# A change to a kernel

A Trainium2 kernel in raw Bass. Each change is traced through the code before it is run; then its result is given, and at the end why.

## The inputs

From the reference program:

~~~python
kernel_name = 'mk_cond_seq_d4_seqx_r4_2608f1'
~~~

The reference program's inputs, by name, type and shape:

~~~text
x: float32 [32, 64, 256]
cond_1024: float32 [32, 256]
mask_BxS_bf0: bool [32, 64]
L0_cond_w_adaln1: float32 [512, 256]
L0_cond_b_adaln1: float32 [512]
L0_cond_w_adaln2: float32 [512, 256]
L0_cond_b_adaln2: float32 [512]
L0_cond_wq: float32 [256, 256]
L0_cond_bq: float32 [256]
L0_cond_wk: float32 [256, 256]
L0_cond_bk: float32 [256]
L0_cond_wv: float32 [256, 256]
L0_cond_bv: float32 [256]
L0_cond_wo: float32 [256, 256]
L0_cond_bo: float32 [256]
L0_cond_w1: float32 [1024, 256]
L0_cond_b1: float32 [1024]
L0_cond_w2: float32 [256, 1024]
L0_cond_b2: float32 [256]
L1_cond_norm1_w: float32 [256]
L1_cond_norm1_b: float32 [256]
L1_cond_norm2_w: float32 [256]
L1_cond_norm2_b: float32 [256]
L1_cond_adaln1_W: float32 [256, 768]
L1_cond_adaln1_b: float32 [768]
L1_cond_adaln2_W: float32 [256, 768]
L1_cond_adaln2_b: float32 [768]
L1_cond_in_proj_W: float32 [256, 1024]
L1_cond_conv_w: float32 [512, 1, 4]
L1_cond_conv_b: float32 [512]
L1_cond_x_proj_W: float32 [512, 80]
L1_cond_dt_proj_W: float32 [16, 512]
L1_cond_dt_proj_b: float32 [512]
L1_cond_A_log: float32 [512, 32]
L1_cond_Dp: float32 [512]
L1_cond_out_proj_W: float32 [512, 256]
L1_cond_w1: float32 [256, 384]
L1_cond_w2: float32 [256, 384]
L1_cond_w3: float32 [384, 256]
L2_cond_Wqkv: float32 [256, 768]
L2_cond_Wproj: float32 [256, 256]
L2_cond_bproj: float32 [256]
L2_cond_W1: float32 [256, 1024]
L2_cond_b1: float32 [1024]
L2_cond_W2: float32 [1024, 256]
L2_cond_b2: float32 [256]
L2_cond_g1: float32 [256]
L2_cond_be1: float32 [256]
L2_cond_g2: float32 [256]
L2_cond_be2: float32 [256]
L2_cond_Wada: float32 [256, 1536]
L2_cond_bada: float32 [1536]
L3_cond_adaln_mamba_w: float32 [256, 768]
L3_cond_adaln_mamba_b: float32 [768]
L3_cond_adaln_mlp_w: float32 [256, 768]
L3_cond_adaln_mlp_b: float32 [768]
L3_cond_mlp_w1: float32 [256, 512]
L3_cond_mlp_w2: float32 [256, 512]
L3_cond_mlp_w3: float32 [512, 256]
L3_cond_fwd_in_w: float32 [256, 1024]
L3_cond_fwd_xproj_w: float32 [512, 640]
L3_cond_fwd_dt_bias: float32 [512]
L3_cond_fwd_A_log: float32 [512, 64]
L3_cond_fwd_D: float32 [512]
L3_cond_fwd_out_w: float32 [512, 256]
L3_cond_bwd_in_w: float32 [256, 1024]
L3_cond_bwd_xproj_w: float32 [512, 640]
L3_cond_bwd_dt_bias: float32 [512]
L3_cond_bwd_A_log: float32 [512, 64]
L3_cond_bwd_D: float32 [512]
L3_cond_bwd_out_w: float32 [512, 256]
~~~

## The kernel

This version passes the check below. Parts that the changes do not touch are left out, as marked.

~~~python
from contextlib import ExitStack
import numpy as np
import concourse.bass as bass
from concourse import mybir
P = 128
D = 256
KC = D // P
BATCH, SEQ = 32, 64
TOKENS = BATCH * SEQ
T = 512
NBLK = TOKENS // T
BB = T // SEQ
PAIRS = BB // 2
TT = T // P
HEADS, HD = 16, 16
HPC = P // HD
MLP = 1024
DI = 512
DC = DI // P
UN = 4
PAIRED = 1
SINGLE = DC - PAIRED
Y_ORDER = [*range(PAIRED, DC), *range(PAIRED)]
ACT_TILES = 2
BASE = 8
CREDIT = 16
EPS = 1e-5
VECTORS = [
    ("L0_cond_b_adaln1", 4), ("L0_cond_b_adaln2", 4), ("L0_cond_bq", 2), ("L0_cond_bk", 2),
    ("L0_cond_bv", 2), ("L0_cond_bo", 2), ("L0_cond_b1", 8), ("L0_cond_b2", 2),
    ("L1_cond_norm1_w", 2), ("L1_cond_norm1_b", 2), ("L1_cond_norm2_w", 2), ("L1_cond_norm2_b", 2),
    ("L1_cond_adaln1_b", 6), ("L1_cond_adaln2_b", 6), ("L1_cond_conv_b", 4),
    ("L1_cond_dt_proj_b", 4), ("L1_cond_Dp", 4),
    ("L2_cond_bproj", 2), ("L2_cond_b1", 8), ("L2_cond_b2", 2), ("L2_cond_g1", 2),
    ("L2_cond_be1", 2), ("L2_cond_g2", 2), ("L2_cond_be2", 2), ("L2_cond_bada", 12),
    ("L3_cond_adaln_mamba_b", 6), ("L3_cond_adaln_mlp_b", 6),
# ... lines 37 to 42 left out
VCONV = _at
NVEC = _at + 16
SITES = [
# ... lines 46 to 58 left out
SCALE, SHIFT, GATE = range(3)
ATTN = {
# ... lines 61 to 64 left out
MAMBA = {
    1: dict(states=32, conv=True, hidden=3, dirs=("", ""), rank=16),
    3: dict(states=64, conv=False, hidden=4, dirs=("fwd_", "bwd_"), rank=None),
}
class Steps:
    def __init__(self, semaphore, names):
        self.semaphore, self.names, self.next = semaphore, names, 0
        self.place = {n: i + 1 for i, n in enumerate(names)}
        assert len(self.place) == len(names)
    def sem(self, name):
        assert self.names[self.next] == name, (self.names[self.next], name)
        self.next += 1
        return self.semaphore
    def count(self, block, name):
        return block * len(self.names) + (BASE + self.place[name])
    def previous(self, block, name):
        ahead = len(self.names) - self.place[name]
        assert ahead < BASE
        return block * len(self.names) + (BASE - ahead)
    def lead(self, name):
        return self.place[name]
    def before(self, block):
        return block * len(self.names) + BASE
def norm_steps(name):
    return [[f"{name}_mean", f"{name}_var"], [f"{name}_square", f"{name}_rstd"], [f"{name}_centred", f"{name}_h"]]
ACT_NORMS = ["next_square", "next_rstd", "ln2_square", "ln2_rstd"]
DVE_NORMS = ["ln2_centred", "next_h", "ln2_h"]
def attention_steps():
# ... lines 93 to 105 left out
    dve += ["end0", "end1"]
    return pe, act, dve, pool
def mamba_steps(cfg):
    pe, act, dve = [], [], []
    for d in range(2):
        if d == 0:
            pe += [f"in{d}_{j}" for j in range(2 * DC)]
        elif not cfg["conv"]:
            pe += [f"in{d}_{j}" for j in range(DC, 2 * DC)]
        if d == 0 or not cfg["conv"]:
            act += [f"in{d}_{j}" for j in range(2 * DC)]
        if cfg["conv"]:
# ... lines 118 to 124 left out
        dve += [f"y{d}_{j}" for j in Y_ORDER]
        if d == 0 and not cfg["conv"]:
            pe += [f"in1_{j}" for j in range(DC)]
        if d == 1:
            pe += ["next_mean"]
            dve += ["next_centred"]
        if d == 1 or not cfg["conv"]:
            pe += [f"out{d}_{j}" for j in range(KC)]
            dve += [f"x{d}_{j}" for j in range(KC)]
    pe += ["next_var", "ln2_mean", "ln2_var"]
    act += ACT_NORMS
    dve += DVE_NORMS
    for j in range(cfg["hidden"]):
        pe += [f"gate{j}", f"up{j}"]
        act += [f"silu{j}"]
        dve += [f"glu{j}"]
    pe += ["down0", "down1"]
    dve += ["end0", "end1"]
    return pe, act, dve, []
def build(nc, a, out, c_rows):
    f32, bf16, u8 = mybir.dt.float32, mybir.dt.bfloat16, mybir.dt.uint8
    ALU, ACT, AX = mybir.AluOpType, mybir.ActivationFunctionType, mybir.AxisListType
    ds = bass.ds
    ctx = ExitStack()
    with ctx:
        def sb(name, shape, dt=f32):
            return ctx.enter_context(nc.sbuf_tensor(name, shape, dt))
        def sem(name):
            return ctx.enter_context(nc.semaphore(name))
        X = sb("x_stream", [P, KC, TOKENS])
        MOD = sb("modulation", [P, len(SITES), 3, KC, BATCH])
        VEC = sb("vectors", [P, NVEC])
        ZERO = sb("zero_col", [P, 1])
        EPSC = sb("eps_col", [P, 1])
        ONEC = sb("one_col", [P, 1])
        COND = sb("cond", [P, KC, BATCH])
        CSILU = sb("cond_silu", [P, KC, BATCH])
        IDENT = sb("ident", [P, P])
        MEAN = sb("mean_weights", [P, P])
        HMASK = sb("head_mask", [P, HPC])
        CAUSAL = sb("causal_add", [P, SEQ])
        KEYADD = sb("key_mask_add", [P, BATCH // 2, SEQ])
        KEYU8 = sb("key_mask", [P, BATCH // 2, SEQ], u8)
        ZROW = sb("zero_block", [P, T], bf16)
        IDB = sb("ident_bf", [P, P], bf16)
        A1 = sb("decay1", [P, DC, 32])
        A3 = sb("decay3", [P, 2, DC, 64])
        WA = sb("weights_a", [P, 6144])
        WC = sb("weights_c", [P, 15360])
        WORK = sb("work", [P, 21504])
        PS = ctx.enter_context(nc.psum_tensor("psum", [P, 8, T], f32))
        def region(base, at, *dims):
            n = int(np.prod(dims))
            v = base[:, at:at + n]
            if len(dims) == 1:
                return v
            names = "abcd"[:len(dims)]
            return v.rearrange(f"p ({' '.join(names)}) -> p {' '.join(names)}",
                               **{k: s for k, s in zip(names[1:], dims[1:])})
        H = H1 = sb("normed1", [P, KC, T])
        H2 = region(WORK, 0, KC, T)
        Q = region(WORK, 1024, KC, T)
        KF = region(WORK, 2048, KC, T)
        KBD = region(WORK, 3072, 2, KC, 2, HPC * SEQ)
        VBD = WORK[:, 7168:9216].rearrange("p (b h r d) -> p b h r d", b=BB, h=HEADS // 2, r=2)
        S = region(WORK, 14336, PAIRS, HEADS, SEQ)
        PT = region(WORK, 11264, 2, HEADS // 2, P)
        AO = region(WORK, 13312, KC, T)
        G = region(WORK, 14336, MLP // P, T)
        XC_A = region(WORK, 18432, KC, T)
        SQ_A = region(WORK, 19456, KC, T)
        RSTD_A = region(WORK, 20480, T)
        LN_A = (XC_A, SQ_A, RSTD_A)
        NEXT_A = (region(WORK, 3072, KC, T), region(WORK, 4096, KC, T), region(WORK, 5120, T))
        TMP_A = region(WORK, 20992, T)
        Z = region(WORK, 1024, DC, T)
        XS = region(WORK, 3072, DC, T)
        DT = region(WORK, 5120, DC, T)
        DTXT = region(WORK, 7168, TT, DI)
        UT = region(WORK, 9216, 2, TT, DI)
        DA = region(WORK, 13312, DC, T)
        HB = region(WORK, 15360, DC, T)
        PR = region(WORK, 17408, DC, T)
        BT = region(WORK, 19456, TT, 64)
        CROW = WORK[0:64, 19712:20224]
        CB = {1: region(WC, 11776, 2, 2, T), 3: region(WA, 512, 2, 2, T)}
        XC_M, SQ_M = region(WORK, 9216, KC, T), region(WORK, 10240, KC, T)
        RSTD_M, TMP_M = region(WORK, 11264, T), region(WORK, 11776, T)
        LN_M = (XC_M, SQ_M, RSTD_M)
        NEXT_M = (region(WORK, 7168, KC, T), region(WORK, 8192, KC, T), region(WORK, 12288, T))
        PR2 = {1: region(WC, 11264, PAIRED, T), 3: region(WA, 0, PAIRED, T)}
        SOFT = PR
        SG = region(WORK, 13312, 4, T)
        GLU = region(WORK, 15360, 4, T)
        XPRE = region(WC, 6656, DC, T)
        YS = region(WC, 8704, DC, T)
        DTR = region(WC, 10752, T)
        mx = sb("row_max", [P, HEADS])
        sm = sb("row_sum", [P, HEADS])
        mx2 = sb("row_max2", [P, HEADS])
        WQKVO = region(WA, 0, KC, 4 * D)
        W1A, W2A = region(WA, 2048, KC, MLP), region(WA, 4096, MLP // P, D)
        W1 = dict(inp=region(WC, 0, KC, 2 * DI), rank=region(WC, 2048, DC, 16), B=region(WC, 2112, DC, 32),
                  C=region(WC, 2240, DC, 32),
                  dt=region(WC, 2624, 1, 512), out=region(WC, 3136, DC, D))
        WM1 = dict(w1=region(WC, 4160, KC, 384), w2=region(WC, 4928, KC, 384), w3=region(WC, 5696, 3, D))
        W3 = [dict(inp=region(WC, o, KC, 2 * DI), dt=region(WC, o + 2048, DC, DI), B=region(WC, o + 4096, DC, 64),
                   C=region(WC, o + 4352, DC, 64),
                   out=region(WC, o + 5120, DC, D)) for o in (0, 6144)]
        WM3 = dict(w1=region(WC, 12288, KC, 512), w2=region(WC, 13312, KC, 512), w3=region(WC, 14336, 4, D))
        ADA, at = {}, 0
        for s in SITES:
            if s["w"] not in ADA:
                n = a[s["w"]].shape[1]
                ADA[s["w"]] = region(WC, at, KC, n)
                at += KC * n
        NADA = len(ADA)
        def vec(name, c):
            return ZERO[:, 0:1] if name is None else VEC[:, VCOL[name] + c:VCOL[name] + c + 1]
        dma_small, dma_ada, dma_x, dma_out = sem("dma_small"), sem("dma_ada"), sem("dma_x"), sem("dma_out")
        dma_w = [sem(f"dma_weights{l}") for l in range(4)]
# ... lines 246 to 255 left out
        for l in range(4):
            lists = attention_steps() if l in ATTN else mamba_steps(MAMBA[l])
            steps.append({e: Steps(sem(f"{e}_steps{l}"), n)
                          for e, n in zip(("pe", "act", "dve", "pool"), lists)})
        crow_out = {l: sem(f"crow_out{l}") for l in MAMBA}
        c_loaded = {l: [sem(f"c_loaded{l}_slot{s}") for s in range(2)] for l in MAMBA}
        scan_sems = {l: {n: sem(f"{n}{l}") for n in (
            "scaled_act",
            "scaled_dve",
            "input_ready",
            "decay_ready",
            "state_ready",
            "prod_ready",
            "sum_done",
            "pair_added",
            "pair_summed",
        )} for l in MAMBA}
        NSMALL = 9
        block = ctx.enter_context(nc.Block())
        @block.sync
        def _(sp):
            def load(dst, src, s):
                sp.dma_start(dst, src).then_inc(s, 16)
            kp = "(k p) n -> p k n"
            load(COND[:, :, :], a["cond_t"].rearrange(kp, p=P), dma_small)
            load(VEC[:, :], a["vectors"], dma_small)
# ... lines 282 to 297 left out
            load(W2A, a["L0_cond_w2"].rearrange(kp, p=P), dma_w[0])
            sp.wait_ge(rank_zeroed, 1)
            xp = a["L1_cond_x_proj_W"].rearrange(kp, p=P)
            load(W1["inp"], a["L1_cond_in_proj_W"].rearrange(kp, p=P), dma_w[1])
# ... lines 302 to 306 left out
            for n in ("w1", "w2", "w3"):
                load(WM1[n], a[f"L1_cond_{n}"].rearrange(kp, p=P), dma_w[1])
            sp.wait_ge(steps[0]["dve"].semaphore, steps[0]["dve"].before(NBLK))
            load(WQKVO[:, :, 0:3 * D], a["L2_cond_Wqkv"].rearrange(kp, p=P), dma_w[2])
            load(WQKVO[:, :, 3 * D:4 * D], a["L2_cond_Wproj"].rearrange(kp, p=P), dma_w[2])
            load(W1A, a["L2_cond_W1"].rearrange(kp, p=P), dma_w[2])
            load(W2A, a["L2_cond_W2"].rearrange(kp, p=P), dma_w[2])
            def spread_c(l, b, d):
                N, ss = MAMBA[l]["states"], scan_sems[l]
                r = b * 2 + d
                sp.wait_ge(steps[l]["dve"].semaphore, steps[l]["dve"].count(b, f"C{d}"))
                sp.dma_start(c_rows[d, 0:N, :], CROW[0:N, :]).then_inc(crow_out[l], 16)
                with sp.Fori(0, N // UN) as i:
                    sp.wait_ge(crow_out[l], r * 16 + 16)
                    for s in range(2):
                        sp.wait_ge(ss["prod_ready"], (r * N + i * UN + 2 * s - 2) * DC + CREDIT)
                        sp.dma_start(CB[l][:, s, :, :],
                                     c_rows[d, ds(i * UN + 2 * s, 2), :].unsqueeze(0).broadcast_to([P, 2, T])
                                     ).then_inc(c_loaded[l][s], 16)
            with sp.Fori(0, NBLK) as b:
                for d in range(2):
                    spread_c(1, b, d)
            sp.wait_ge(steps[1]["dve"].semaphore, steps[1]["dve"].before(NBLK))
            for w, pre in zip(W3, ("fwd_", "bwd_")):
                xp = a[f"L3_cond_{pre}xproj_w"].rearrange(kp, p=P)
                load(w["inp"], a[f"L3_cond_{pre}in_w"].rearrange(kp, p=P), dma_w[3])
                load(w["dt"], xp[:, :, 0:DI], dma_w[3])
                load(w["B"], xp[:, :, DI:DI + 64], dma_w[3])
                load(w["C"], xp[:, :, DI + 64:DI + 128], dma_w[3])
                load(w["out"], a[f"L3_cond_{pre}out_w"].rearrange(kp, p=P), dma_w[3])
            for n in ("w1", "w2", "w3"):
                load(WM3[n], a[f"L3_cond_mlp_{n}"].rearrange(kp, p=P), dma_w[3])
            with sp.Fori(0, NBLK) as b:
                for d in range(2):
                    spread_c(3, b, d)
                sp.wait_ge(steps[3]["dve"].semaphore, steps[3]["dve"].count(b, "end1"))
                sp.dma_start(out.rearrange(kp, p=P)[:, :, ds(b * T, T)], X[:, :, ds(b * T, T)]).then_inc(dma_out, 16)
            sp.wait_ge(dma_out, 16 * NBLK)
        NW = [6, 9, 4, 2 * 5 + 3]
        @block.tensor
        def _(pe):
# ... lines 348 to 351 left out
            for i, s in enumerate(SITES):
                for kind, first in enumerate((s["scale"], s["shift"], s["gate"])):
                    if first is None:
                        continue
                    for c in range(KC):
                        o = ((i * 3 + kind) * KC + c) * BATCH
                        for k in range(KC):
                            last = nc.tensor.matmul(
                                flat[:, o:o + BATCH], ADA[s["w"]][:, k, (first + c) * P:(first + c + 1) * P],
                                (CSILU if s["silu"] else COND)[:, k, :], start=(k == 0), stop=(k == KC - 1))
            last.then_inc(mods_psum, 1)
            pe.wait_ge(const_ready, 3)
            pe.wait_ge(dma_x, 16 * NBLK)
            for l in range(4):
                st = steps[l]
                mine = st["pe"]
                pe.sem_inc(mine.semaphore, BASE)
                if l in MAMBA:
                    for n in ("input_ready", "sum_done", "pair_summed"):
# ... lines 371 to 376 left out
                def average(bank, moving, done):
                    for k in range(KC):
                        last = nc.tensor.matmul(PS[:, bank, :], MEAN[:, :], moving[k],
                                                start=(k == 0), stop=(k == KC - 1))
                    last.then_inc(done, 1)
                LN, NEXT = (LN_A, NEXT_A) if l in ATTN else (LN_M, NEXT_M)
# ... lines 383 to 386 left out
                with pe.Fori(0, NBLK) as b:
                    def after(engine, name):
                        pe.wait_ge(st[engine].semaphore, st[engine].count(b, name))
                    pe.wait_ge(st["dve"].semaphore, st["dve"].previous(b, "next_h"))
                    def next_mean(bank):
                        nxt = ((b + 1) % NBLK) * T
                        average(bank, [X[:, k, ds(nxt, T)] for k in range(KC)], mine.sem("next_mean"))
                    def norms(bank, next_bank, ready):
                        after("act", "next_square")
                        average(next_bank + 1, [NEXT[1][:, k, :] for k in range(KC)], mine.sem("next_var"))
                        after("dve", ready)
                        average(bank, [X[:, k, ds(b * T, T)] for k in range(KC)], mine.sem("ln2_mean"))
                        after("act", "ln2_square")
                        average(bank + 1, [LN[1][:, k, :] for k in range(KC)], mine.sem("ln2_var"))
                    def linear(name, psum, weights, moving, chunks):
                        for k in range(chunks):
                            last = nc.tensor.matmul(psum, weights[k], moving[k],
                                                    start=(k == 0), stop=(k == chunks - 1))
                        last.then_inc(mine.sem(name), 1)
# ... lines 406 to 426 left out
                        def score(p):
                            after("pool", f"kbd{p}")
                            if p >= 2:
                                after("dve", f"sub{p - 2}")
                            for c in range(KC):
                                for r in range(2):
                                    o = (2 * p + r) * SEQ
                                    last = nc.tensor.matmul(
                                        PS[64 * r:64 * r + 64, 2 * (p % 2) + c, :], Q[:, c, o:o + SEQ],
                                        KBD[:, p % 2, c, r, :], start=True, stop=True)
                            last.then_inc(mine.sem(f"score{p}"), 1)
# ... lines 438 to 489 left out
                    N = cfg["states"]
                    hs = [H1[:, k, :] for k in range(KC)]
                    h2 = [H2[:, k, :] for k in range(KC)]
                    def project_in(d, chunks):
                        for j in chunks:
                            linear(f"in{d}_{j}", PS[:, (4 + j) % 8, :],
                                   [(W1 if l == 1 else W3[d])["inp"][:, k, j * P:(j + 1) * P] for k in range(KC)],
                                   hs, KC)
                    for d in range(2):
# ... lines 499 to 508 left out
                        if cfg["conv"]:
# ... lines 510 to 516 left out
                            for j in range(DC):
                                nc.tensor.matmul(PS[:, 4 + j, :], w["dt"][:, 0, j * P:(j + 1) * P], DTR,
                                                 start=True, stop=True).then_inc(mine.sem(f"dt{d}_{j}"), 1)
                        else:
                            after("act", f"in{d}_{DC - 1}")
                            for j in range(DC):
# ... lines 523 to 532 left out
                        for j in range(DC):
                            if j % 2 == 0:
                                after("dve", f"dtx{d}_{j // 2}")
                            for t in range(TT):
                                last = nc.tensor.transpose(PS[:, 4 + t, j * P:(j + 1) * P],
                                                           HB[:, j, t * P:(t + 1) * P], IDENT[:, :])
                        last.then_inc(mine.sem(f"dtx{d}"), 1)
                        runc = (b * 2 + d) * (N * DC) + CREDIT
                        run_act = (b * 2 + d) * (N * ACT_TILES) + CREDIT
                        run_dve = (b * 2 + d) * (N * (TT - ACT_TILES)) + CREDIT
                        run_pair = (b * 2 + d) * (N // 2 * PAIRED) + CREDIT
                        after("act", f"dtx{d}")
                        after("dve", f"dtxt{d}")
                        for j in range(DC):
                            nc.tensor.matmul(PS[:, j, :], IDB[:, :], ZROW[:, :], start=True, stop=False)
                        def transpose_input(n, j, parity):
                            if j == 0:
                                pe.wait_ge(ss["scaled_act"], run_act + (n + 1) * ACT_TILES)
                                pe.wait_ge(ss["scaled_dve"], run_dve + (n + 1) * (TT - ACT_TILES))
                            pe.wait_ge(ss["state_ready"], runc + n * DC + (j + 1 - DC))
                            for t in range(TT):
                                last = nc.tensor.transpose(PS[:, 4 + j, t * P:(t + 1) * P],
                                                           UT[:, parity, t, j * P:(j + 1) * P], IDENT[:, :])
                            last.then_inc(ss["input_ready"], 1)
                        def add_up(n, j, final):
                            pe.wait_ge(ss["prod_ready"], runc + n * DC + (j + 1))
                            nc.tensor.matmul(PS[:, j, :], IDENT[:, :], PR[:, j, :], start=False,
                                             stop=final).then_inc(ss["sum_done"], 1)
                        def add_up_pair(pair, j, final):
                            pe.wait_ge(ss["pair_added"], run_pair + pair * PAIRED + (j + 1))
                            nc.tensor.matmul(PS[:, j, :], IDENT[:, :], PR2[l][:, j, :], start=False,
                                             stop=final).then_inc(ss["pair_summed"], 1)
                        for j in range(DC):
                            transpose_input(0, j, 0)
                        def states(i, final):
                            for k in range(UN):
                                n = i * UN + k
                                more = not (final and k == UN - 1)
                                for j in range(DC):
                                    if more:
                                        transpose_input(n + 1, j, (k + 1) % 2)
                                    if j >= PAIRED:
                                        add_up(n, j, not more)
                                if k % 2:
                                    for j in range(PAIRED):
                                        add_up_pair(i * (UN // 2) + k // 2, j, not more)
                        with pe.Fori(0, N // UN - 1) as i:
                            states(i, False)
                        states(N // UN - 1, True)
                        pe.wait_ge(ss["state_ready"], runc + N * DC)
                        if d == 1:
                            next_mean(6)
                        elif not cfg["conv"]:
                            project_in(1, range(DC))
                        if d == 1 or not cfg["conv"]:
                            last = [None] * KC
                            for k in Y_ORDER:
                                after("dve", f"y{d}_{k}")
                                for c in range(KC):
                                    last[c] = nc.tensor.matmul(PS[:, 2 + 2 * d + c, :], w["out"][:, k, c * P:(c + 1) * P],
                                                               HB[:, k, :], start=(k == Y_ORDER[0]),
                                                               stop=(k == Y_ORDER[-1]))
                            for c in range(KC):
                                last[c].then_inc(mine.sem(f"out{d}_{c}"), 1)
                    m = WM1 if l == 1 else WM3
                    norms(0, 6, "x1_1")
                    after("dve", "ln2_h")
# ... lines 600 to 611 left out
        def _(act):
            f = nc.scalar.activation
            EXP_LN, GELU, SILU = 6, 10, 18
            def tables(which):
                act.add_instruction(mybir.InstLoadActFuncSet(
                    name=nc.get_next_instruction_name(), engine=act.engine, act_func_set_id=which, ins=[], outs=[]))
# ... lines 618 to 624 left out
            for l in range(4):
                st = steps[l]
                mine = st["act"]
                act.sem_inc(mine.semaphore, BASE)
                if l in MAMBA:
                    ss = scan_sems[l]
                    for n in ("scaled_act", "decay_ready"):
                        act.sem_inc(ss[n], CREDIT)
                def square(xc, sq, done):
                    f(sq, xc, ACT.Square).then_inc(done, 1)
                def rsqrt(bank, rstd, done):
                    f(rstd, PS[:, bank, :], ACT.Ln, bias=EPSC[:, 0:1])
                    act.drain()
                    f(rstd, rstd, ACT.Exp, scale=-0.5).then_inc(done, 1)
                LN, NEXT = (LN_A, NEXT_A) if l in ATTN else (LN_M, NEXT_M)
# ... lines 640 to 647 left out
                with act.Fori(0, NBLK) as b:
                    def after(engine, name):
                        act.wait_ge(st[engine].semaphore, st[engine].count(b, name))
                    def norms(bank, next_bank):
                        after("dve", "next_centred")
                        square(NEXT[0], NEXT[1], mine.sem("next_square"))
                        after("pe", "next_var")
                        rsqrt(next_bank + 1, NEXT[2], mine.sem("next_rstd"))
                        after("dve", "ln2_centred")
                        square(LN[0], LN[1], mine.sem("ln2_square"))
                        after("pe", "ln2_var")
                        rsqrt(bank + 1, LN[2], mine.sem("ln2_rstd"))
# ... lines 660 to 675 left out
                        def exps(p):
                            after("dve", f"sub{p}")
                            f(S[:, p, :, :], S[:, p, :, :], ACT.Exp).then_inc(mine.sem(f"exp{p}"), 1)
# ... lines 679 to 700 left out
                    N = cfg["states"]
                    for d in range(2):
# ... lines 703 to 745 left out
                        with act.Fori(0, N // UN) as i:
                            for k in range(UN):
                                n = i * UN + k
                                act.wait_ge(ss["input_ready"], runc + n * DC - DC)
                                for t in range(ACT_TILES):
                                    f(UT[:, k % 2, t, :], DTXT[:, t, :], ACT.Copy,
                                      scale=BT[:, t, ds(n, 1)]).then_inc(ss["scaled_act"], 1)
                                for j in range(DC):
                                    act.wait_ge(ss["state_ready"], runc + n * DC + (j + 1 - DC))
                                    seqs = DA[:, j, :].rearrange("p (b s) -> p b s", s=SEQ)
                                    dts = DT[:, j, :].rearrange("p (b s) -> p b s", s=SEQ)
# ... lines 757 to 764 left out
        def _(dve):
# ... lines 766 to 772 left out
            v.tensor_copy(IDB[:, :], IDENT[:, :])
            v.tensor_scalar(KEYADD[:, :, :], KEYU8[:, :, :], -3e38, 10.0, ALU.mult, ALU.mult).then_inc(const_ready, 1)
            dve.wait_ge(decay_exp, 1)
            v.tensor_scalar(A1[:, :, :], A1[:, :, :], -1.0, None, ALU.mult)
            v.tensor_scalar(A3[:, :, :, :], A3[:, :, :, :], -1.0, None, ALU.mult)
            dve.wait_ge(mods_psum, 1)
            flat = PS[:, 0:3, :].rearrange("p b n -> p (b n)")
            for i, s in enumerate(SITES):
                for kind, first in enumerate((s["scale"], s["shift"], s["gate"])):
                    if first is not None:
                        o = (i * 3 + kind) * KC * BATCH
                        c = VCOL[s["b"]] + first
# ... lines 785 to 791 left out
            for i, s in enumerate(SITES):
                if s["norm"]:
                    wcol, bcol = (VEC[:, VCOL[n]:VCOL[n] + KC].unsqueeze(2).broadcast_to([P, KC, BATCH])
                                  for n in s["norm"])
                    v.tensor_tensor(TMP_A[:, 0:KC * BATCH].rearrange("p (c n) -> p c n", c=KC),
                                    MOD[:, i, SCALE, :, :], bcol, ALU.mult)
                    dve.drain()
                    v.tensor_tensor(MOD[:, i, SHIFT, :, :], MOD[:, i, SHIFT, :, :],
                                    TMP_A[:, 0:KC * BATCH].rearrange("p (c n) -> p c n", c=KC), ALU.add)
                    v.tensor_tensor(MOD[:, i, SCALE, :, :], MOD[:, i, SCALE, :, :], wcol, ALU.mult)
                    dve.drain()
            v.tensor_copy(ZERO[:, :], ZERO[:, :]).then_inc(mods_ready, 1)
            for l in range(4):
                st = steps[l]
                mine = st["dve"]
                if l in MAMBA:
                    for n in ("scaled_dve", "state_ready", "pair_added"):
                        dve.sem_inc(scan_sems[l][n], CREDIT)
                if l == 0:
                    dve.wait_ge(dma_x, 16 * NBLK)
                def seqs(ap):
                    return ap.rearrange("p (b s) -> p b s", s=SEQ)
                def modulation(site, kind, c, b):
                    return MOD[:, site, kind, c, ds(b * BB, BB)].unsqueeze(2).broadcast_to([P, BB, SEQ])
                def centre(bank, xc, b, done):
                    for c in range(KC):
                        last = v.tensor_tensor(xc[:, c, :], X[:, c, ds(b * T, T)], PS[:, bank, :], ALU.subtract)
                    last.then_inc(done, 1)
                def scale_norm(site, xc, h, b):
                    for c in range(KC):
                        v.tensor_tensor(seqs(h[:, c, :]), seqs(xc[:, c, :]), modulation(site, SCALE, c, b), ALU.mult)
                def modulate(site, rstd, h, b, done):
                    for c in range(KC):
                        v.tensor_tensor(h[:, c, :], h[:, c, :], rstd, ALU.mult)
                    dve.drain()
                    for c in range(KC):
                        last = v.tensor_tensor(seqs(h[:, c, :]), seqs(h[:, c, :]), modulation(site, SHIFT, c, b),
                                               ALU.add)
                    last.then_inc(done, 1)
                LN, NEXT = (LN_A, NEXT_A) if l in ATTN else (LN_M, NEXT_M)
# ... lines 832 to 840 left out
                dve.drain()
                dve.sem_inc(mine.semaphore, BASE)
                with dve.Fori(0, NBLK) as b:
                    def after(engine, name):
                        dve.wait_ge(st[engine].semaphore, st[engine].count(b, name))
                    def xblk(c):
                        return X[:, c, ds(b * T, T)]
                    def mod(site, kind, c):
                        return modulation(site, kind, c, b)
                    nxt = (b + 1) % NBLK
                    def next_centre(bank):
                        after("pe", "next_mean")
                        centre(bank, NEXT[0], nxt, mine.sem("next_centred"))
                        dve.drain()
                        scale_norm(2 * l, NEXT[0], H1, nxt)
                    def norms(bank):
                        after("pe", "ln2_mean")
                        centre(bank, LN[0], b, mine.sem("ln2_centred"))
                        dve.drain()
                        scale_norm(2 * l + 1, LN[0], H2, b)
                        after("act", "next_rstd")
                        modulate(2 * l, NEXT[2], H1, nxt, mine.sem("next_h"))
                        after("act", "ln2_rstd")
                        modulate(2 * l + 1, LN[2], H2, b, mine.sem("ln2_h"))
                    def residual(name, c, bank, bias, site, tmp):
                        if site is None:
                            v.scalar_tensor_tensor(out=xblk(c), in0=PS[:, bank, :], scalar=bias, in1=xblk(c),
                                                   op0=ALU.add, op1=ALU.add).then_inc(mine.sem(name), 1)
                            return
                        v.scalar_tensor_tensor(out=seqs(tmp), in0=seqs(PS[:, bank, :]), scalar=bias,
                                               in1=mod(site, GATE, c), op0=ALU.add, op1=ALU.mult)
                        dve.drain()
                        v.tensor_tensor(xblk(c), xblk(c), tmp, ALU.add).then_inc(mine.sem(name), 1)
                        dve.drain()
                    if l in ATTN:
# ... lines 876 to 890 left out
                        def normalise(p):
                            s = S[:, p, :, :]
                            after("act", f"exp{p}")
                            v.reduce_sum(sm[:, :], s, AX.X)
                            dve.drain()
                            v.reciprocal(mx2[:, :], sm[:, :])
                            dve.drain()
                            v.tensor_tensor(s, s, mx2[:, :].unsqueeze(2).broadcast_to([P, HEADS, SEQ]),
                                            ALU.mult).then_inc(mine.sem(f"norm{p}"), 1)
                            dve.drain()
                        dve.drain()
# ... lines 902 to 917 left out
                    N = cfg["states"]
                    for d in range(2):
# ... lines 920 to 922 left out
                        if cfg["conv"]:
                            if d == 1:
                                dve.drain()
                            for tap in range(3, -1, -1):
                                shift = 3 - tap
                                for j in range(DC):
# ... lines 929 to 931 left out
                                    wt = VEC[:, col:col + 1]
                                    src, dst = seqs(XPRE[:, j, :]), seqs(HB[:, j, :])
                                    if shift == 0:
                                        last = v.tensor_scalar(HB[:, j, :], XPRE[:, j, :], wt, None, ALU.mult)
                                        continue
                                    to, fr = (slice(shift, SEQ), slice(0, SEQ - shift))
                                    if d == 1:
                                        to, fr = fr, to
                                    last = v.scalar_tensor_tensor(out=dst[:, :, to], in0=src[:, :, fr], scalar=wt,
                                                                  in1=dst[:, :, to], op0=ALU.mult, op1=ALU.add)
                                    if shift == 3:
                                        last.then_inc(mine.sem(f"conv{d}_{j}"), 1)
# ... lines 944 to 951 left out
                        for h in range(2):
# ... lines 953 to 955 left out
                            dve.drain()
                            v.tensor_tensor(HB[:, two, :], DT[:, two, :], XS[:, two, :],
                                            ALU.mult).then_inc(mine.sem(f"dtx{d}_{h}"), 1)
                        first = 0 if d == 0 else SEQ - 1
                        v.memset(DA.rearrange("p j (b s) -> p (j b) s", s=SEQ)[:, :, first:first + 1], 0.0)
                        dve.drain()
                        after("pe", f"dtx{d}")
                        for t in range(ACT_TILES, TT):
                            last = v.tensor_copy(DTXT[:, t, :], PS[:, 4 + t, :])
                        last.then_inc(mine.sem(f"dtxt{d}"), 1)
                        dve.drain()
                        after("act", f"B{d}")
                        runc = (b * 2 + d) * (N * DC) + CREDIT
                        def scale_input(n, parity):
                            dve.wait_ge(ss["input_ready"], runc + n * DC - DC)
                            for t in range(ACT_TILES, TT):
                                v.tensor_scalar(UT[:, parity, t, :], DTXT[:, t, :], BT[:, t, ds(n, 1)], None,
                                                ALU.mult).then_inc(ss["scaled_dve"], 1)
                        def states(i, final):
                            for k in range(UN):
                                n = i * UN + k
                                for j in range(DC):
                                    dve.wait_ge(ss["input_ready"], runc + n * DC + (j + 1))
                                    dve.wait_ge(ss["decay_ready"], runc + n * DC + (j + 1))
                                    dve.wait_ge(ss["prod_ready"], runc + n * DC + (j + 1 - DC))
                                    step = slice(None, None, -1) if d else slice(None)
                                    v.tensor_tensor_scan(HB[:, j, step], DA[:, j, step], PS[:, 4 + j, step],
                                                         0.0, ALU.mult, ALU.add).then_inc(ss["state_ready"], 1)
                                    if j == 0 and not (final and k == UN - 1):
                                        scale_input(n + 1, (k + 1) % 2)
                                    if k % 2 and 0 <= j - (DC - PAIRED) < PAIRED:
                                        add_pair(n, j - (DC - PAIRED))
                        def add_pair(n, j):
                            dve.wait_ge(ss["prod_ready"], runc + n * DC + (j + 1))
                            v.tensor_tensor(PR2[l][:, j, :], PR2[l][:, j, :], PR[:, j, :],
                                            ALU.add).then_inc(ss["pair_added"], 1)
                        scale_input(0, 0)
                        with dve.Fori(0, N // UN - 1) as i:
                            states(i, False)
                        states(N // UN - 1, True)
                        into = YS if l == 1 and d == 0 else HB
                        dve.drain()
                        for j in Y_ORDER:
                            if j == PAIRED:
                                dve.wait_ge(ss["sum_done"], (b * 2 + d) * (N * SINGLE) + (CREDIT + N * SINGLE))
                            elif j == 0:
                                dve.wait_ge(ss["pair_summed"],
                                            (b * 2 + d) * (N // 2 * PAIRED) + (CREDIT + N // 2 * PAIRED))
                            last = v.scalar_tensor_tensor(out=into[:, j, :], in0=XS[:, j, :], scalar=vec(skip, j),
                                                          in1=PS[:, j, :], op0=ALU.mult, op1=ALU.add)
                            if l == 1 and d == 0:
                                last.then_inc(mine.sem(f"y{d}_{j}"), 1)
                        dve.drain()
                        if l == 1 and d == 0:
                            continue
                        if l == 1:
                            for j in range(DC):
                                v.tensor_tensor(HB[:, j, :], HB[:, j, :], YS[:, j, :], ALU.add)
                            dve.drain()
                        for j in Y_ORDER:
                            v.tensor_tensor(HB[:, j, :], HB[:, j, :], Z[:, j, :],
                                            ALU.mult).then_inc(mine.sem(f"y{d}_{j}"), 1)
                        if d == 1:
                            next_centre(6)
# ... lines 1020 to 1023 left out
                    for j in range(cfg["hidden"]):
                        after("pe", f"up{j}")
                        after("act", f"silu{j}")
                        v.tensor_tensor(GLU[:, j, :], SG[:, j, :], PS[:, 2 * j + 1, :],
                                        ALU.mult).then_inc(mine.sem(f"glu{j}"), 1)
                    for c in range(KC):
                        after("pe", f"down{c}")
# ... lines 1031 to 1033 left out
        def _(pool):
# ... lines 1035 to 1042 left out
            pool.sem_inc(const_ready, 1)
            pool.wait_ge(mods_psum, 1)
            g.memset(W1["dt"], 0.0)
            g.memset(DTR, 0.0)
            pool.drain()
            pool.sem_inc(rank_zeroed, 1)
            for l in range(4):
                st = steps[l]
                mine = st["pool"]
                pool.sem_inc(mine.semaphore, BASE)
                if l == 2:
                    pool.wait_ge(steps[1]["dve"].semaphore, steps[1]["dve"].before(NBLK))
                    g.memset(VBD, 0.0).then_inc(vbd_zeroed, 1)
                if l in MAMBA:
                    pool.sem_inc(scan_sems[l]["prod_ready"], CREDIT)
                with pool.Fori(0, NBLK) as b:
                    if l in ATTN:
                        pool.wait_ge(st["act"].semaphore, st["act"].count(b, "k1"))
                        for p in range(PAIRS):
                            if p >= 2:
                                pool.wait_ge(st["pe"].semaphore, st["pe"].count(b, f"score{p - 2}"))
                            for c in range(KC):
                                for r in range(2):
                                    o = (2 * p + r) * SEQ
                                    last = g.tensor_tensor(
                                        KBD[:, p % 2, c, r, :].rearrange("p (h m) -> p h m", m=SEQ),
                                        KF[:, c, o:o + SEQ].unsqueeze(1).broadcast_to([P, HPC, SEQ]),
                                        HMASK[:, :].unsqueeze(2).broadcast_to([P, HPC, SEQ]), ALU.mult)
                            last.then_inc(mine.sem(f"kbd{p}"), 1)
                        continue
                    cfg, ss = MAMBA[l], scan_sems[l]
                    N = cfg["states"]
                    for d in range(2):
                        run_c = (b * 2 + d) * (N // UN * 16) + 16
                        runc = (b * 2 + d) * (N * DC) + CREDIT
                        run_single = (b * 2 + d) * (N * SINGLE) + CREDIT
                        run_pair = (b * 2 + d) * (N // 2 * PAIRED) + CREDIT
                        with pool.Fori(0, N // UN) as i:
                            for k in range(UN):
                                n = i * UN + k
                                if k % 2 == 0:
                                    pool.wait_ge(c_loaded[l][k // 2], run_c + i * 16)
                                for j in range(DC):
                                    pool.wait_ge(ss["state_ready"], runc + n * DC + (j + 1))
                                    into = PR[:, j, :]
                                    if j >= PAIRED:
                                        pool.wait_ge(ss["sum_done"], run_single + n * SINGLE + (j + 1 - DC))
                                    elif k % 2 == 0:
                                        pool.wait_ge(ss["pair_added"],
                                                     run_pair + (i * (UN // 2) + k // 2) * PAIRED + (j + 1 - PAIRED))
                                    else:
                                        pool.wait_ge(ss["pair_summed"],
                                                     run_pair + (i * (UN // 2) + k // 2) * PAIRED + (j + 1 - PAIRED))
                                        into = PR2[l][:, j, :]
                                    g.tensor_tensor(into, HB[:, j, :], CB[l][:, k // 2, k % 2, :],
                                                    ALU.mult).then_inc(ss["prod_ready"], 1)
_TRANSPOSED = ("L0_cond_w_adaln1", "L0_cond_w_adaln2", "L0_cond_wq", "L0_cond_wk", "L0_cond_wv",
               "L0_cond_wo", "L0_cond_w1", "L0_cond_w2")
_PLAIN = ("L1_cond_adaln1_W", "L1_cond_adaln2_W", "L1_cond_in_proj_W", "L1_cond_x_proj_W", "L1_cond_dt_proj_W",
# ... lines 1102 to 1106 left out
def kernel(**inputs):
# ... lines 1108 to 1122 left out
    for name, value in laid.items():
        value = np.ascontiguousarray(value)
        feeds[f"in_{name}"] = value
        aps[name] = nc.dram_tensor(f"in_{name}", value.shape, mybir.dt.from_np(value.dtype), kind="ExternalInput").ap()
    out = nc.dram_tensor("out_t", (D, TOKENS), mybir.dt.float32, kind="ExternalOutput").ap()
    c_rows = nc.dram_tensor("c_rows", (2, 64, T), mybir.dt.float32, kind="Internal").ap()
# ... lines 1129 to 1132 left out
~~~

## The check

Each version is built for the chip and then run in the instruction-level simulator with its race detector on. The run must end, and the outputs must be finite and agree with the reference within bounds. A version can fail by a data race, a semaphore race, a deadlock, NaN or inf, wrong values, a read of memory that it has not written, or a refusal by the build. The simulator fills memory that was never written with NaN and refuses most reads of bytes that still belong to an earlier tile.

## Change 1, to the kernel above

~~~diff
--- before.py
+++ after.py
@@ -18,10 +18,11 @@
 DI = 512
 DC = DI // P
 UN = 4
-PAIRED = 1
+PAIRED = 2
 SINGLE = DC - PAIRED
+VECTOR_PRODUCTS = 1
 Y_ORDER = [*range(PAIRED, DC), *range(PAIRED)]
-ACT_TILES = 2
+ACT_TILES = 3
 BASE = 8
 CREDIT = 16
 EPS = 1e-5
@@ -207,7 +208,7 @@
         PR = region(WORK, 17408, DC, T)
         BT = region(WORK, 19456, TT, 64)
         CROW = WORK[0:64, 19712:20224]
-        CB = {1: region(WC, 11776, 2, 2, T), 3: region(WA, 512, 2, 2, T)}
+        CB = {1: region(WC, 11264 + PAIRED * T, 2, 2, T), 3: region(WA, PAIRED * T, 2, 2, T)}
         XC_M, SQ_M = region(WORK, 9216, KC, T), region(WORK, 10240, KC, T)
         RSTD_M, TMP_M = region(WORK, 11264, T), region(WORK, 11776, T)
         LN_M = (XC_M, SQ_M, RSTD_M)
@@ -266,6 +267,7 @@
             "decay_ready",
             "state_ready",
             "prod_ready",
+            "prod_vector",
             "sum_done",
             "pair_added",
             "pair_summed",
@@ -320,6 +322,7 @@
                     sp.wait_ge(crow_out[l], r * 16 + 16)
                     for s in range(2):
                         sp.wait_ge(ss["prod_ready"], (r * N + i * UN + 2 * s - 2) * DC + CREDIT)
+                        sp.wait_ge(ss["pair_added"], (r * (N // 2) + i * (UN // 2) + s - 1) * PAIRED + CREDIT)
                         sp.dma_start(CB[l][:, s, :, :],
                                      c_rows[d, ds(i * UN + 2 * s, 2), :].unsqueeze(0).broadcast_to([P, 2, T])
                                      ).then_inc(c_loaded[l][s], 16)
@@ -805,7 +808,7 @@
                 st = steps[l]
                 mine = st["dve"]
                 if l in MAMBA:
-                    for n in ("scaled_dve", "state_ready", "pair_added"):
+                    for n in ("scaled_dve", "state_ready", "prod_vector", "pair_added"):
                         dve.sem_inc(scan_sems[l][n], CREDIT)
                 if l == 0:
                     dve.wait_ge(dma_x, 16 * NBLK)
@@ -966,6 +969,7 @@
                         dve.drain()
                         after("act", f"B{d}")
                         runc = (b * 2 + d) * (N * DC) + CREDIT
+                        run_vector = (b * 2 + d) * (N // 2 * VECTOR_PRODUCTS) + CREDIT
                         def scale_input(n, parity):
                             dve.wait_ge(ss["input_ready"], runc + n * DC - DC)
                             for t in range(ACT_TILES, TT):
@@ -978,14 +982,33 @@
                                     dve.wait_ge(ss["input_ready"], runc + n * DC + (j + 1))
                                     dve.wait_ge(ss["decay_ready"], runc + n * DC + (j + 1))
                                     dve.wait_ge(ss["prod_ready"], runc + n * DC + (j + 1 - DC))
+                                    if k % 2 == 0 and j < VECTOR_PRODUCTS:
+                                        dve.wait_ge(ss["prod_vector"], run_vector
+                                                    + (i * (UN // 2) + k // 2) * VECTOR_PRODUCTS
+                                                    + (j + 1 - VECTOR_PRODUCTS))
                                     step = slice(None, None, -1) if d else slice(None)
                                     v.tensor_tensor_scan(HB[:, j, step], DA[:, j, step], PS[:, 4 + j, step],
                                                          0.0, ALU.mult, ALU.add).then_inc(ss["state_ready"], 1)
                                     if j == 0 and not (final and k == UN - 1):
                                         scale_input(n + 1, (k + 1) % 2)
+                                    if k % 2 and j == max(VECTOR_PRODUCTS, 1):
+                                        for c in range(VECTOR_PRODUCTS):
+                                            multiply_odd(i, k, c)
                                     if k % 2 and 0 <= j - (DC - PAIRED) < PAIRED:
-                                        add_pair(n, j - (DC - PAIRED))
-                        def add_pair(n, j):
+                                        add_pair(i, k, j - (DC - PAIRED))
+                        def multiply_odd(i, k, j):
+                            dve.wait_ge(ss["state_ready"], runc + (i * UN + k) * DC + (j + 1))
+                            dve.wait_ge(c_loaded[l][k // 2], (b * 2 + d) * (N // UN * 16) + i * 16 + 16)
+                            dve.wait_ge(ss["pair_summed"], (b * 2 + d) * (N // 2 * PAIRED)
+                                        + (i * (UN // 2) + k // 2) * PAIRED + (CREDIT + j + 1 - PAIRED))
+                            v.tensor_tensor(PR2[l][:, j, :], HB[:, j, :], CB[l][:, k // 2, 1, :],
+                                            ALU.mult).then_inc(ss["prod_vector"], 1)
+                        def add_pair(i, k, j):
+                            n = i * UN + k
+                            if j < VECTOR_PRODUCTS:
+                                n = n - 1
+                                dve.wait_ge(ss["prod_vector"], run_vector
+                                            + (i * (UN // 2) + k // 2) * VECTOR_PRODUCTS + (j + 1))
                             dve.wait_ge(ss["prod_ready"], runc + n * DC + (j + 1))
                             v.tensor_tensor(PR2[l][:, j, :], PR2[l][:, j, :], PR[:, j, :],
                                             ALU.add).then_inc(ss["pair_added"], 1)
@@ -1084,6 +1107,9 @@
                                     pool.wait_ge(c_loaded[l][k // 2], run_c + i * 16)
                                 for j in range(DC):
                                     pool.wait_ge(ss["state_ready"], runc + n * DC + (j + 1))
+                                    if k % 2 and j < VECTOR_PRODUCTS:
+                                        pool.sem_inc(ss["prod_ready"], 1)
+                                        continue
                                     into = PR[:, j, :]
                                     if j >= PAIRED:
                                         pool.wait_ge(ss["sum_done"], run_single + n * SINGLE + (j + 1 - DC))
~~~

### Trace

1. The hunks in order.
- Constants: PAIRED 1→2, SINGLE 3→2, Y_ORDER [2,3,0,1], VECTOR_PRODUCTS=1, ACT_TILES 2→3.
- CB moves behind the larger PR2.
- New semaphore prod_vector.
- SP waits on pair_added before each CB load.
- DVE credits prod_vector with 16, and run_vector is defined.
- DVE: new wait before scan j=0 at even k; multiply_odd reads HB[0] and CB and writes PR2[0]; add_pair takes (i,k,j).
- Pool: at odd k, j=0, the product is replaced by `pool.sem_inc(ss["prod_ready"], 1)`.

2. Space. Layer 1: PR2 is WC 11264..12288 and CB 12288..14336, inside 15360 and above DTR (10752..11264). WM3 overlaps but loads after `steps[1]["dve"].before(NBLK)`. Layer 3: PR2 is WA 0..1024 and CB 1024..3072, inside 6144. Both fit.

3. ACT_TILES=3. ACT raises scaled_act 3 per state and DVE raises scaled_dve 1 per state. PE waits run_act+(n+1)*3 and run_dve+(n+1)*1, which match. DVE copies DTXT[3] from bank 7 alone. The ACT copies of DTXT and its scan constants are left out and are not judged.

4. Pool counts with PAIRED=2, first run, values above the credit.
- sum_done, wait n*2+(j-3). PE raises it at j=2,3. For j=2 the wait is 2n-1, which is add_up(n-1,2); for j=3 it is 2n, add_up(n-1,3). These are the previous readers of PR[j].
- Even k, pair q, pair_added wait 2q+j-1: j=0 is add_pair(q-1,0), j=1 is add_pair(q-1,1), the readers of PR[j].
- Odd k, j=1, pair_summed 2q: add_up_pair(q-1,1), the reader of PR2[1].
- Final DVE waits: sum_done at j==2 for 2N, pair_summed at j==0 for N. PE gives exactly these per run.

5. multiply_odd, n=1. `state_ready` ≥ 16+4+1 is its own scan(1,0), a completion wait. c_loaded[0] ≥ 16 equals Pool's run_c. pair_summed ≥ 16+2q-1 is add_up_pair(q-1,0), the reader of PR2[0], and is met by credit at q=0. All operands are fp32 SBUF starting at partition 0, legal for DVE. The next overwrite of HB[0], scan(2,0), waits prod_vector ≥ 16+q with q=1, i.e. 17, the multiply of state 1. Closed by the new wait.

6. add_pair. At odd k, j=2 calls add_pair(0) and j=3 calls add_pair(1). add_pair(0) waits prod_vector 16+q+1 (this pair's multiply) and prod_ready (n-1)*4+1, Pool's PR[0] product of the even state. add_pair(1) waits n*4+2, meant as Pool's PR2[1] product. Whether these counts name the intended increments is step 8's question.

7. CB reload. Does SP overwrite a slot that DVE still reads? For global pair Q, slot s was last used by pair Q-2. SP waits pair_added ≥ (Q-1)*2+16, both adds of pair Q-2, and add_pair(Q-2,0) follows that pair's prod_vector wait. Closed. Deadlock test: within a run, once the `crow_out` wait is met, the load for Q needs only work up to pair Q-2, which needs the load for Q-2. multiply_odd of pair q needs PE's add_up_pair(q-1,0), issued after add_up(n-2,3) and transposes to (n-1,3), all fed by earlier scans. No cycle.

8. The bare increment on Pool. Is prod_ready still counted in program order? Pool's stream around n=1:
- (0,3): waits state_ready ≥ 20, then `g.tensor_tensor(PR[3], HB[3], CB...).then_inc(prod_ready, 1)`, meant to give 20.
- (1,0): waits state_ready ≥ 21, then `pool.sem_inc(prod_ready, 1)`, meant to give 21.
No drain stands between them. The Trainium skill, page "PSUM — Partial Sum Buffer", states that the sequencer waits only for earlier instructions to be dispatched, so, with no drain or wait for their completion before it, an increment made by a sequencer instruction is no completion signal. The printed Pool code puts `pool.drain()` before `pool.sem_inc(rank_zeroed, 1)`; the new line has none.

9. Can state_ready reach 21 before product (0,3) ends? scan(1,0) waits prod_ready ≥ 16+4+(1-4)=17, product (0,0) only. Its input_ready wait is transpose_input(1,0), which needs state_ready 17 and the scaled inputs of state 1, and on PE precedes every add_up of state 0. Its decay wait needs scan(0,0). None depends on product (0,3). Pool also lags: the Trainium skill, page "GPSIMD Engine Reference", puts two-input products at about twice DVE's time. So 21 is typically already reached when (0,3) is dispatched, and the bare increment can land while that product runs.

10. Who waits on 20? PE's add_up(0,3): `runc + n*DC + (j+1)` = 20, then a matmul reading PR[3]. DVE's scan(1,3): 16+4+0 = 20, then an overwrite of HB[3], which product (0,3) reads. With the count at 19 or lower and products in flight, either the product's completion or the bare increment can lift it to 20. The wait of add_up(0,2) at 19 is exposed likewise if product (0,2) is still queued. The pattern repeats at every odd state: for the last pair of layer 1's first run, n=31, values 16+124=140 and 141 are interchangeable. SP's wait on multiples of 4 at even-state boundaries counts up to (odd,3), after the bare increment of that state, but a later bare increment is two states away and gated by CB loads; it is the lesser exposure.

11. Weighing. Space, counts and the new prod_vector and pair_added waits close. The fault is the undrained `pool.sem_inc` on prod_ready beside engine-attached increments of the same semaphore. It is first met in layer 1, block 0, n=1: the wait ≥ 20 can be met by two different increments. The unordered accesses to PR[3] and HB[3] follow from that ambiguity, so the semaphore race ranks first and the data race second. The forecast is failure by a semaphore race.

Verdict before the run: it fails with a semaphore race (chance of passing: 22 in 100).

### Result

The version failed with a semaphore race.

~~~text
SemaphoreRace: Pool (I-8375) increments semaphore 154:prod_ready1 from 20 to 21 and is not ordered after DVE (I-5809)'s wait for it >= 18, which can be met by Pool (I-8345) (incremented it to 18) and also by this update: on hardware the wait may pass after either.
~~~

## Trying a fix

Step 8 found this fault. Pool I-8375 is the bare `pool.sem_inc` of state 1, 20 to 21; I-8345 is product (0,1), reaching 18; DVE I-5809 waits 18 before scan(1,1). Pool's earlier completions must precede the bare increment; no other undrained one is printed on `prod_ready`.

~~~diff
--- before.py
+++ after.py
@@ -1109,4 +1109,5 @@
                                     pool.wait_ge(ss["state_ready"], runc + n * DC + (j + 1))
                                     if k % 2 and j < VECTOR_PRODUCTS:
+                                        pool.drain()
                                         pool.sem_inc(ss["prod_ready"], 1)
                                         continue
~~~

The drain holds the bare increment until Pool's earlier products have completed and raised `prod_ready`, so it is ordered after every increment that the wait for 18 counts, and likewise at each odd state. No count or space total changes. The drain waits only for products already issued, whose own waits are met, so it adds no cycle. The remaining risk is a hidden fault, such as the left-out ACT lines under `ACT_TILES = 3`; the printed waits appear closed. Chance of passing: 88 in 100.

The patched version passed the check.

The run confirms that a drain before the bare increment is enough for this check; the patched version was not run on a chip. It cures the fault and keeps the whole change, but Pool now empties at each odd state and gives up queueing product (n,1) behind state n-1's. Recounting the waits without the skipped product is another place to mend. "no other undrained one is printed" is false: `pool.sem_inc(scan_sems[l]["prod_ready"], CREDIT)` has no drain, harmlessly, before the layer's products.

## Why change 1 failed

The Trainium skill, page "PSUM — Partial Sum Buffer", gives the rule: a sequencer instruction waits only for earlier instructions to be dispatched, so, with no drain or wait for their completion before it, its increment is no completion signal. Before the change, each increment of `prod_ready` during the scan rode on a product as `.then_inc`. A chip is exposed to the same early release (not run): scan(1,1) could overwrite HB[1] while Pool still reads it.

The trace in hindsight. Step 8 decided it, and step 9 holds: scan(1,0) waits for 17 only. Step 11 is false in "first met … the wait ≥ 20": the message reports a wait ≥ 18, that of scan(1,1), so the exposure starts at product (0,1). Step 10 went down only to 19. Its "lesser exposure" of SP is no exposure: Pool's next bare increment, at an odd state n, comes after Pool's wait on `state_ready` for scan(n,0), and that scan waited on `prod_ready` for product (n-1,0), so the increment is ordered after every increment that SP's wait counts. The message reports no race on PR[3] or HB[3]; with the drain alone added, the patched version passed. Step 3 left ACT's unprinted lines unjudged; the patch does not touch ACT_TILES.

To carry over. When a change moves one operation off an engine and keeps the semaphore count with a bare `sem_inc`, list every wait on that semaphore that may still be pending when the increment issues, down to the lowest value, and check whether the increment can meet it while the intended producer is still in flight.
